# Gated cross-attention to a memory with residual and RMS normalisation

A Trainium2 kernel in raw Bass, and a series of changes to it. Each change is traced through the code, then its result is given.

The kernel projects blocks of 512 rows through `w_mem` into queries, takes softmax attention over `mem` per unit of 128 rows, then forms a sigmoid gate, adds the gated result to `x` and applies an RMS norm; the buffer widths fit `D` = 1024, `CT` = 4 and `MB` = 4. The sync queue issues the DMAs, the vector engine transposes and forms the low halves, the scalar engine forms the high halves and the exponentials, and the PE multiplies each high/low pair in three passes. Gate blocks, `x` blocks and weight items pass through `a_in` in the order of `HEAD`; queries, probabilities and attention outputs go through DRAM scratch. SBUF regions such as `F`, `R1`, `R2` and `R3` are reused by views from phase to phase. Only explicit semaphores order the engines, most waits naming a count computed from the unit, block or tile index.

## The inputs

The reference program's inputs, by name, type and shape:

~~~text
x: float32 [4, 1024, 1024]
ctx_1024: float32 [4, 2048, 512]
L0_xattn_W_mem: float32 [1024, 512]
L0_xattn_W_gate: float32 [1024, 2048]
L0_xattn_b_gate: float32 [1024]
L0_xattn_norm_w: float32 [1024]
~~~

## The kernel

This version passes the check below. Parts that the changes do not touch are left out, as marked.

~~~python
from contextlib import ExitStack
import concourse.bass as bass
from concourse import mybir
ALU = mybir.AluOpType
ACT = mybir.ActivationFunctionType
AX_X = mybir.AxisListType.X
F32 = mybir.dt.float32
F32R = mybir.dt.float32r
P = 128
NQ = 4
SQ = 32
BANK = 512
HI, LO = 0, 1
PASSES = ((HI, HI), (HI, LO), (LO, HI))
RMS_EPS = 1e-6
def build(nc, x, mem, w_mem, w_gate, b_gate, norm_w, out):
    NB, N, D = x.shape
    _, M, C = mem.shape
    ROWS = NB * N
    NBLK = ROWS // BANK
    NUNIT = ROWS // P
    UPB = N // P
    DT = D // P
    CT = C // P
    MB = M // BANK
    TPB = BANK // P
    DH = D // BANK
    GB = D // BANK
    CHX = D // NQ
    CHC = C // NQ
    SCALE = float(D) ** -0.5
# ... lines 32 to 34 left out
    q_dram = nc.dram_tensor("q_scratch", [NUNIT, P, CT * 2 * P], F32).ap()
    am_dram = nc.dram_tensor("am_scratch", [NUNIT, P, TPB * CHC], F32).ap()
    prob_dram = nc.dram_tensor("prob_scratch", [NUNIT, P, M], F32).ap()
    wg1_dram = nc.dram_tensor("wg1_scratch", [P, DT, D], F32).ap()
    wm_dram = nc.dram_tensor("wm_scratch", [P, CT, D], F32).ap()
    wc_dram = nc.dram_tensor("wc_scratch", [P, CT, D], F32).ap()
    with ExitStack() as ctx:
        def sb(name, shape, dt):
            return ctx.enter_context(nc.sbuf_tensor(name, shape, dt))
        def sem(name):
            return ctx.enter_context(nc.semaphore(name))
        KW = 256
# ... lines 47 to 49 left out
        F = sb("region_f", [P, 48 * KW], F32)
# ... lines 51 to 65 left out
        a_in = F[:, 0:16 * KW]
        a_tf = F[:, 16 * KW:32 * KW]
        a_wf = F[:, 32 * KW:48 * KW].rearrange("p (t c) -> p t c", t=DT)
        a_ef = F[:, 32 * KW:48 * KW]
        a_wc = prob[:].rearrange("p (c n) -> p c n", c=CT)
        b_mt = R1[:, :].rearrange("p (j h t m) -> p j h t m", j=MB, h=2, t=CT)
        b_mn = R2[:, :].rearrange("p (j h s c) -> p j h s c", j=MB, h=2, s=TPB)
        b_pt = R3[:, 0:16 * KW].rearrange("p (h k n) -> p h k n", h=2, k=MB * TPB)
        b_q = R3[:, 16 * KW:20 * KW].rearrange("p (c h n) -> p c h n", c=CT, h=2)
        b_in = [F[:, 8 * KW * s:8 * KW * (s + 1)] for s in range(4)]
        b_tf = [F[:, 4 * KW * s:4 * KW * (s + 1)] for s in (8, 9, 0, 1, 2, 3, 4, 5)]
        MN_SLOT = (3, 0, 1, 2)
        b_px = F[:, 40 * KW:48 * KW]
        c_wg1 = R1[:, :].rearrange("p (t h d) -> p t h d", t=DT, h=2)
        c_xl0 = c_wg1[:, DT - 1, LO]
        c_wc = R2[:, 0:32 * KW].rearrange("p (t h d) -> p t h d", t=CT, h=2)
        c_wm = R2[:, 32 * KW:64 * KW].rearrange("p (t h d) -> p t h d", t=CT, h=2)
        c_xt = [R3[:, 16 * KW:20 * KW], R3[:, 0:4 * KW]]
        c_at = [R3[:, 4 * KW:6 * KW], R3[:, 6 * KW:8 * KW]]
# ... lines 85 to 91 left out
        bank = [ctx.enter_context(nc.psum_tensor(f"bank{i}", [P, BANK], F32)) for i in range(7)]
# ... lines 93 to 100 left out
        xt_hi, xt_ready = sem("xt_hi"), sem("xt_ready")
        wt_stored = sem("wt_stored")
        q_half, q_done = sem("q_half"), sem("q_done")
        q_hi, q_ready = sem("q_hi"), sem("q_ready")
        wc_stored, q_stored = sem("wc_stored"), sem("q_stored")
        mt_loaded = [sem(f"mt_loaded{j}") for j in range(MB)]
        mn_loaded = [sem(f"mn_loaded{j}") for j in range(MB)]
        mt_t, mt_hi, mt_ready = sem("mt_t"), sem("mt_hi"), sem("mt_ready")
        mn_hi, mn_ready = sem("mn_hi"), sem("mn_ready")
        uq_loaded = sem("uq_loaded")
        s_done, max_done, max_all, neg_ready = sem("s_done"), sem("max_done"), sem("max_all"), sem("neg_ready")
        exp_done, sum_done, inv_done = sem("exp_done"), sem("sum_done"), sem("inv_done")
        p_stored = [sem(f"p_stored{j}") for j in range(MB)]
        px_loaded = sem("px_loaded")
        pt_t, pt_hi, pt_ready = sem("pt_t"), sem("pt_hi"), sem("pt_ready")
        av_done, am_ready, am_stored = sem("av_done"), sem("am_ready"), sem("am_stored")
        wg1_loaded = [sem(f"wg1_loaded{t}") for t in range(DT)]
        wcm_loaded = [sem(f"wcm_loaded{t}") for t in range(2 * CT)]
        wg1_hi, wg1_ready, wcm_hi, wcm_ready = sem("wg1_hi"), sem("wg1_ready"), sem("wcm_hi"), sem("wcm_ready")
        vec_loaded = sem("vec_loaded")
        xin_loaded, ain_loaded, xres_loaded = sem("xin_loaded"), sem("ain_loaded"), sem("xres_loaded")
        cx0_early_ready = sem("cx0_early_ready")
        cx_t, cx_hi, cx_ready, cx_used = sem("cx_t"), sem("cx_hi"), sem("cx_ready"), sem("cx_used")
        ca_t, ca_hi, ca_ready = sem("ca_t"), sem("ca_hi"), sem("ca_ready")
        z_done, z_biased, gate_done = sem("z_done"), sem("z_biased"), sem("gate_done")
        c_done, mul_done, fused_done = sem("c_done"), sem("mul_done"), sem("fused_done")
        sq_done, var_done, rstd_done = sem("sq_done"), sem("var_done"), sem("rstd_done")
        out_ready, out_stored = sem("out_ready"), sem("out_stored")
        HEAD = ("G0", "G1", "E0", "X0", "X1", "E1", "X2", "X3", "E2", "X4")
        HEAD_BLOCKS = tuple(name for name in HEAD if name[0] != "E")
        NHB = len(HEAD_BLOCKS)
        NHX = NHB - GB
        NBLOCKS = GB + NBLK
        def item_of_x(n):
            return n + len(HEAD) - NHX
        def load_quadrants(eng, dst, src, width, signal, part=(0, 1)):
            chunk = width // NQ
            lo, hi = chunk // part[1] * part[0], chunk // part[1] * (part[0] + 1)
            v = dst.rearrange("p (b f) -> p b f", f=chunk)
            for q in range(NQ):
                eng.dma_start(v[SQ * q:SQ * (q + 1), :, lo:hi],
                              src[:, chunk * q + lo:chunk * q + hi].rearrange("(b i) f -> i b f", i=SQ)
                              ).then_inc(signal, 16)
        def transpose_blocks(dst, src, tiles, part=(0, 1)):
            ts = slice(tiles // part[1] * part[0], tiles // part[1] * (part[0] + 1))
            return nc.vector.transpose(dst.rearrange("p (t b i) -> p t b i", t=tiles, i=SQ)[:, ts],
                                       src.rearrange("p (b t j) -> p t b j", t=tiles, j=SQ)[:, ts])
        def quarter_count(even, halves, q):
            return (even if q % 2 == 0 else halves), q // 2 + 1
        def quarter_tiles(q):
            return slice(DT // 4 * q, DT // 4 * (q + 1))
        def w_quarter(half, c):
            ts = slice(DT // 2 * half, DT // 2 * (half + 1))
            return (a_wf.rearrange("p t (q c j) -> p t c q j", q=NQ, j=SQ)[:, ts, c],
                    *(a_w[:, part, ts, P * c:P * (c + 1)].rearrange("p t (q j) -> p t q j", q=NQ)
                      for part in (HI, LO)))
        HPJ = 2
        MTS = MB * HPJ
        WG1_EARLY = 5
        MN_EARLY = 2
        def mt_half(part, h):
            w = BANK // HPJ
            return b_mt[:, h // HPJ, part, :, w * (h % HPJ):w * (h % HPJ + 1)]
        def tf_half(h):
            return b_tf[h].rearrange("p (t m) -> p t m", t=CT)
        def minus_hi(dst, src, hi):
            return nc.vector.tensor_tensor(dst, src, hi.bitcast(F32), ALU.subtract)
        block = ctx.enter_context(nc.Block())
        @block.sync
        def _(sp):
            for h in range(2):
# ... lines 172 to 175 left out
                load_quadrants(sp, a_in, w_gate[0:BANK, D:2 * D], D, g0_loaded[h], part=(h, 2))
            def load_item(name, n):
                sp.wait_ge(item_t, n)
                k = int(name[1])
                if name[0] == "G":
                    load_quadrants(sp, a_in, w_gate[BANK * k:BANK * (k + 1), D:2 * D], D, item_loaded)
                elif name[0] == "X":
                    load_quadrants(sp, a_in, x_rows[BANK * k:BANK * (k + 1), :], D, item_loaded)
                elif name == "E2":
                    load_quadrants(sp, a_in, w_mem, C, item_loaded)
                else:
                    load_quadrants(sp, a_in, w_gate[BANK * k:BANK * (k + 1), 0:D], D, item_loaded)
            def store_wt(e):
                sp.wait_ge(item_t, HEAD.index(f"E{e}") + 1)
                if e < 2:
                    sp.dma_start(wg1_dram[:, :, BANK * e:BANK * (e + 1)],
                                 a_ef.rearrange("p (t n) -> p t n", t=DT)).then_inc(wt_stored, 16)
                else:
                    sp.dma_start(wm_dram, a_ef.rearrange("p (t n) -> p t n", t=CT)).then_inc(wt_stored, 16)
            def store_wc(k):
                sp.wait_ge(q_ready, CT * (k + 1))
                sp.dma_start(wc_dram[:, :, BANK * k:BANK * (k + 1)], a_wc).then_inc(wc_stored, 16)
            def store_q(n):
                sp.wait_ge(q_ready, (n + (GB + 1)) * CT)
                sp.dma_start(q_dram[bass.ds(n * TPB, TPB)].rearrange("u p f -> p u f"),
                             a_q.bitcast(F32).rearrange("p u c h n -> p u (c h n)")).then_inc(q_stored, 16)
            load_item("G1", 1)
            load_item("E0", 2)
            load_item("X0", 3)
            store_wc(0)
            load_item("X1", 4)
            store_wt(0)
            store_wc(1)
            load_item("E1", 5)
            load_item("X2", 6)
            store_q(0)
            load_item("X3", 7)
            store_wt(1)
            store_q(1)
            load_item("E2", 8)
            load_item("X4", 9)
            store_q(2)
            store_wt(2)
            with sp.Fori(NHX, NBLK) as n:
                sp.wait_ge(item_t, n + item_of_x(0))
                load_quadrants(sp, a_in, x_rows[bass.ds(n * BANK, BANK), :], D, item_loaded)
                store_q(n - 2)
            def load_mt(b, j):
                load_quadrants(sp, b_in[j], mem[b, BANK * j:BANK * (j + 1), :], C, mt_loaded[j])
            def load_mn(b, j):
                v = b_in[MN_SLOT[j]].rearrange("p (s c) -> p s c", s=TPB)
                for q in range(NQ):
                    r = M // NQ * q + P * j
                    sp.dma_start(v[SQ * q:SQ * (q + 1)],
                                 mem[b, r:r + P, :].rearrange("(s i) c -> i s c", i=SQ)).then_inc(mn_loaded[j], 16)
            def load_q(unit):
                sp.dma_start(b_q.bitcast(F32).rearrange("p c h n -> p (c h n)"), q_dram[unit]).then_inc(uq_loaded, 16)
            def store_am(i):
                sp.wait_ge(am_ready, i + 1)
                v = am_dram[i].rearrange("(q i) (b c) -> b i q c", q=NQ, b=TPB)
                for b in range(TPB):
                    sp.dma_start(v[b], am_out[SQ * b:SQ * (b + 1), :].rearrange("i (q c) -> i q c", q=NQ)
                                 ).then_inc(am_stored, 16)
            sp.wait_ge(item_t, item_of_x(NBLK))
            load_mt(0, 0)
            load_mt(0, 1)
            store_q(NBLK - 2)
            sp.wait_ge(xt_ready, 2 * NBLOCKS)
            load_mt(0, 2)
            load_mt(0, 3)
            sp.wait_ge(q_stored, 16 * (NBLK - 1))
            load_q(0)
            store_q(NBLK - 1)
            def mn_slot_free(b, j):
                if j == 0:
                    sp.wait_ge(mt_t, b * MTS + MTS)
                else:
                    sp.wait_ge(mt_ready, b * MTS + HPJ * (j + 1))
            def exchange(unit, first=False):
                def there(j):
                    sp.wait_ge(exp_done, unit * MB + j + 1)
                    cols = slice(BANK * j, BANK * (j + 1))
                    sp.dma_start(prob_dram[unit, :, cols], prob[:, cols]).then_inc(p_stored[j], 16)
                def back(j):
                    sp.wait_ge(p_stored[j], (unit + 1) * 16)
                    if j == 0 and not first:
                        sp.wait_ge(pt_t, unit * MB)
                    sp.dma_start(b_px[SQ * j:SQ * (j + 1)].rearrange("i (b m) -> i b m", b=TPB),
                                 prob_dram[unit, :, BANK * j:BANK * (j + 1)].rearrange("(b i) m -> i b m", i=SQ)
                                 ).then_inc(px_loaded, 16)
                there(0)
                there(1)
                for j in range(2, MB):
                    there(j)
                    back(j - 2)
                back(MB - 2)
                back(MB - 1)
            sp.wait_ge(s_done, MB)
            load_q(1)
            mn_slot_free(0, 0)
            load_mn(0, 0)
            exchange(0, first=True)
            for j in range(1, MB):
                mn_slot_free(0, j)
                load_mn(0, j)
            def step_sp(i, unit_after_next=True, softmax=True):
                if unit_after_next:
                    sp.wait_ge(s_done, (i + 2) * MB)
                    load_q(i + 2)
                if softmax:
                    exchange(i + 1)
                store_am(i)
            def load_next_mt(b, j):
                sp.wait_ge(mn_ready, (b + 1) * MB)
                load_mt(b + 1, j)
            def load_next_mn(b, j):
                mn_slot_free(b + 1, j)
                load_mn(b + 1, j)
            sp.wait_ge(q_stored, 16 * NBLK)
            step_sp(0)
            with sp.Fori(0, NB - 1) as b:
# ... lines 297 to 302 left out
                load_next_mn(b, 0)
                sp.wait_ge(s_done, (b * UPB + 8) * MB)
                load_q(b * UPB + 8)
                exchange(b * UPB + 7)
# ... lines 307 to 311 left out
            LB = (NB - 1) * UPB
            sp.wait_ge(mn_ready, NB * MB)
            sp.wait_ge(wt_stored, 3 * 16)
            sp.wait_ge(wc_stored, GB * 16)
            load_quadrants(sp, c_xin, x_rows[0:P, :], D, xin_loaded)
            for u in range(1, 6):
                step_sp(LB + u)
                if u < 5:
                    for t in (2 * u - 2, 2 * u - 1):
                        sp.dma_start(f_wg1[t], wg1_dram[:, t]).then_inc(wg1_loaded[t], 16)
            exchange(NUNIT - 1)
            store_am(NUNIT - 2)
            for t in range(2 * CT):
                if t < 2 * CT - 1:
                    sp.wait_ge(wg1_ready, t + 2)
                else:
                    sp.wait_ge(pt_t, NUNIT * MB)
                sp.dma_start(f_wcm[t], (wc_dram if t < CT else wm_dram)[:, t % CT]).then_inc(wcm_loaded[t], 16)
            sp.dma_start(c_ain, am_dram[0]).then_inc(ain_loaded, 16)
            for j in range(MB):
                sp.wait_ge(p_stored[j], 16 * NUNIT)
            sp.dma_start(c_bias, b_gate.rearrange("(a d) -> a d", a=1).to_broadcast([P, D])).then_inc(vec_loaded, 16)
            sp.dma_start(c_nw, norm_w.rearrange("(a d) -> a d", a=1).to_broadcast([P, D])).then_inc(vec_loaded, 16)
            store_am(NUNIT - 1)
            def load_inputs(k):
                sp.wait_ge(cx_t, k)
                load_quadrants(sp, c_xin, x_rows[bass.ds(k * P, P), :], D, xin_loaded)
                sp.wait_ge(ca_t, k)
                sp.dma_start(c_ain, am_dram[k]).then_inc(ain_loaded, 16)
            def store_out(k):
                sp.wait_ge(out_ready, k + 1)
                sp.dma_start(out_rows[bass.ds(k * P, P), :], c_out).then_inc(out_stored, 16)
            def next_residual(k):
                sp.wait_ge(fused_done, k + 1)
                sp.dma_start(c_xres, x_rows[bass.ds(k * P + P, P), :]).then_inc(xres_loaded, 16)
            load_inputs(1)
            sp.wait_ge(wcm_ready, CT)
            sp.dma_start(c_xres, x_rows[0:P, :]).then_inc(xres_loaded, 16)
            sp.wait_ge(am_stored, 64 * NUNIT)
            with sp.Fori(0, NUNIT - 2) as k:
                load_inputs(k + 2)
# ... lines 353 to 356 left out
            for h in range(DH):
                sp.wait_ge(out_ready, NUNIT + h)
                cols = slice(BANK * h, BANK * (h + 1))
                sp.dma_start(out_rows[ROWS - P:ROWS, cols], c_out[:, cols]).then_inc(out_stored, 16)
            sp.wait_ge(out_stored, 16 * (NUNIT - 1 + DH))
        @block.gpsimd
        def _(pool):
            nc.gpsimd.memset(m_half[:], -0.5).then_inc(const_ready, 1)
            pool.wait_ge(const_ready, 1)
            with pool.Fori(0, NUNIT) as k:
                pool.wait_ge(var_done, k + 1)
                nc.gpsimd.tensor_tensor(rstd[:], mean_sq[:], m_half[:], ALU.pow).then_inc(rstd_done, 1)
        @block.scalar
        def _(act):
            def split_w(half):
                act.wait_ge(w_loaded[half], 16 * NQ)
                for c in range(CT):
                    src, hi, _ = w_quarter(half, c)
                    nc.scalar.copy(hi, src).then_inc(w_hi, 1)
            def split_half(half):
                n = DT // 2 * BANK
                nc.scalar.copy(a_xt[:, HI, DT // 2 * half:DT // 2 * (half + 1), :].rearrange("p t n -> p (t n)"),
                               a_tf[:, n * half:n * (half + 1)]).then_inc(xt_hi, 1)
            def evacuate_q(k, free):
                free()
                for c in range(CT):
                    act.wait_ge(q_done, k * CT + c + 1)
                    nc.scalar.copy(a_q[:, :, c, HI, :], bank[c][:].rearrange("p (u n) -> p u n", u=TPB)
                                   ).then_inc(q_hi, 1)
            def evacuate_wc(k):
                if k > 0:
                    act.wait_ge(wc_stored, 16 * k)
                for c in range(CT):
                    act.wait_ge(q_done, k * CT + c + 1)
                    nc.scalar.copy(a_wc[:, c], bank[c][:]).then_inc(q_ready, 1)
            def split_quarter(q):
                signal, _ = quarter_count(x0_even_hi, xt_hi, q)
                nc.scalar.copy(a_xt[:, HI, quarter_tiles(q), :],
                               a_tf.rearrange("p (t n) -> p t n", t=DT)[:, quarter_tiles(q)]).then_inc(signal, 1)
# ... lines 396 to 422 left out
            def mt_split(b, halves):
                for h in halves:
                    act.wait_ge(mt_t, b * MTS + h + 1)
                    nc.scalar.copy(mt_half(HI, h), tf_half(h)).then_inc(mt_hi, 1)
            def mn_split(b, j):
                act.wait_ge(mn_loaded[j], (b + 1) * (16 * NQ))
                nc.scalar.copy(b_mn[:, j, HI].rearrange("p s c -> p (s c)"), b_in[MN_SLOT[j]]).then_inc(mn_hi, 1)
            def exps(unit, stored=True):
                act.wait_ge(neg_ready, unit + 1)
                if stored:
                    for j in range(MB):
                        act.wait_ge(p_stored[j], unit * 16)
                for j in range(MB):
                    nc.scalar.activation(prob[:, BANK * j:BANK * (j + 1)], bank[j][:], ACT.Exp, bias=neg_max[:],
                                         scale=SCALE, accum_out=sum_part[:, j:j + 1]).then_inc(exp_done, 1)
            def wg1_split(tiles):
                for t in tiles:
                    act.wait_ge(wg1_loaded[t], 16)
                    nc.scalar.copy(c_wg1[:, t, HI], f_wg1[t]).then_inc(wg1_hi, 1)
            def step_act(i, mn_of=None, mt_of=None, mn_next=None, softmax=True, first=False, weights=False):
# ... lines 443 to 452 left out
                if mt_of is not None:
                    act.wait_ge(s_done, (mt_of * UPB) * MB)
                    mt_split(mt_of, range(0, MTS // 2))
                if weights:
                    act.wait_ge(s_done, NUNIT * MB)
                    wg1_split(range(0, DT // 2))
                    act.wait_ge(cx_t, 1)
# ... lines 460 to 467 left out
                if mn_next is not None:
                    for g in range(MN_EARLY):
                        act.wait_ge(av_done, (mn_next * UPB - 1) * MB + g + 1)
                        mn_split(mn_next, g)
            mt_split(0, range(0, MTS // 2))
            evacuate_q(NBLOCKS - 1, lambda: act.wait_ge(q_stored, 16 * (NBLK - 1)))
            mt_split(0, range(MTS // 2, MTS))
            exps(0, stored=False)
# ... lines 476 to 483 left out
            LB = (NB - 1) * UPB
# ... lines 485 to 488 left out
            def split_x(k):
                act.wait_ge(cx_t, k + 1)
                nc.scalar.copy(c_xt[HI], c_xtf).then_inc(cx_hi, 1)
            def split_am(k):
                act.wait_ge(ca_t, k + 1)
                nc.scalar.copy(c_at[HI], c_atf).then_inc(ca_hi, 1)
            def unit_act(k, following=True):
                if following:
                    act.wait_ge(cx_used, k + 1)
                    split_x(k + 1)
                for h in range(DH):
                    act.wait_ge(z_biased, k * DH + h + 1)
                    v = c_z[:, BANK * h:BANK * (h + 1)]
                    nc.scalar.activation(v, v, ACT.Sigmoid).then_inc(gate_done, 1)
                if following:
                    act.wait_ge(c_done, k * DH + DH)
                    split_am(k + 1)
            def wcm_tile(part, t):
                return (c_wc if t < CT else c_wm)[:, t % CT, part]
            for t in range(2 * CT):
                act.wait_ge(av_done, (NUNIT - 1) * MB + t // 2 + 1)
                act.wait_ge(wcm_loaded[t], 16)
                nc.scalar.copy(wcm_tile(HI, t), f_wcm[t]).then_inc(wcm_hi, 1)
            split_am(0)
            with act.Fori(0, NUNIT - 1) as k:
                unit_act(k)
            unit_act(NUNIT - 1, following=False)
        @block.vector
        def _(dve):
            def split_w(half):
                for c in range(CT):
                    dve.wait_ge(w_hi, half * CT + c + 1)
                    src, hi, lo = w_quarter(half, c)
                    minus_hi(lo, src, hi).then_inc(w_ready, 1)
            def transpose_item(count, dst=a_tf, tiles=DT):
                dve.wait_ge(item_loaded, (count - 1) * (16 * NQ))
                transpose_blocks(dst, a_in, tiles).then_inc(item_t, 1)
            def split_half(count, half):
                dve.wait_ge(xt_hi, count)
                n = DT // 2 * BANK
                sl = slice(DT // 2 * half, DT // 2 * (half + 1))
                minus_hi(a_xt[:, LO, sl, :].rearrange("p t n -> p (t n)"), a_tf[:, n * half:n * (half + 1)],
                         a_xt[:, HI, sl, :].rearrange("p t n -> p (t n)")).then_inc(xt_ready, 1)
            def evacuate_q(k, between=lambda c: None):
                for c in range(CT):
                    between(c)
                    dve.wait_ge(q_hi, (k - GB) * CT + c + 1)
                    minus_hi(a_q[:, :, c, LO, :], bank[c][:].rearrange("p (u n) -> p u n", u=TPB),
                             a_q[:, :, c, HI, :]).then_inc(q_ready, 1)
            def split_quarter(q):
                hi_signal, count = quarter_count(x0_even_hi, xt_hi, q)
                ready_signal, _ = quarter_count(x0_even_ready, xt_ready, q)
                dve.wait_ge(hi_signal, count)
                minus_hi(a_xt[:, LO, quarter_tiles(q), :],
                         a_tf.rearrange("p (t n) -> p t n", t=DT)[:, quarter_tiles(q)],
                         a_xt[:, HI, quarter_tiles(q), :]).then_inc(ready_signal, 1)
            for half in range(2):
                split_w(half)
                dve.wait_ge(g0_loaded[half], 16 * NQ)
                for q in (2 * half, 2 * half + 1):
                    transpose_blocks(a_tf, a_in, DT, part=(q, 4)).then_inc(g0_quarter_t if q < 3 else item_t, 1)
                for q in (2 * half, 2 * half + 1):
                    split_quarter(q)
# ... lines 552 to 575 left out
            def mt_transpose(b, h):
                dve.wait_ge(mt_loaded[h // HPJ], (b + 1) * (16 * NQ))
                if h >= 2:
                    dve.wait_ge(mt_t, b * MTS + h // HPJ * HPJ)
                rows = b_in[h // HPJ].rearrange("p (b t j) -> p t b j", t=CT, j=SQ)
                nb = BANK // SQ // HPJ
                nc.vector.transpose(tf_half(h).rearrange("p t (b i) -> p t b i", i=SQ),
                                    rows[:, :, nb * (h % HPJ):nb * (h % HPJ + 1)]).then_inc(mt_t, 1)
            def mt_split(b, h):
                dve.wait_ge(mt_hi, b * MTS + h + 1)
                minus_hi(mt_half(LO, h), tf_half(h), mt_half(HI, h)).then_inc(mt_ready, 1)
            def mn_split(b, j):
                dve.wait_ge(mn_hi, b * MB + j + 1)
                minus_hi(b_mn[:, j, LO].rearrange("p s c -> p (s c)"), b_in[MN_SLOT[j]],
                         b_mn[:, j, HI].rearrange("p s c -> p (s c)")).then_inc(mn_ready, 1)
            def block_max(unit, j):
                dve.wait_ge(s_done, unit * MB + j + 1)
                nc.vector.reduce_max(max_part[:, j:j + 1], bank[j][:], AX_X).then_inc(max_done, 1)
            def unit_max(unit):
                dve.wait_ge(max_done, unit * MB + MB)
                nc.vector.reduce_max(row_max[:], max_part[:], AX_X).then_inc(max_all, 1)
                dve.wait_ge(max_all, unit + 1)
                nc.vector.tensor_scalar(neg_max[:], row_max[:], -SCALE, None, ALU.mult).then_inc(neg_ready, 1)
            def unit_sum(unit):
                dve.wait_ge(exp_done, unit * MB + MB)
                nc.vector.reduce_sum(row_sum[:], sum_part[:], AX_X).then_inc(sum_done, 1)
            def unit_inverse(unit):
                dve.wait_ge(sum_done, unit + 1)
                nc.vector.reciprocal(row_inv[:], row_sum[:]).then_inc(inv_done, 1)
            def normalise_am(i, stored):
                dve.wait_ge(av_done, i * MB + MB)
                if stored:
                    dve.wait_ge(am_stored, i * 64)
                dve.wait_ge(inv_done, i + 1)
                nc.vector.tensor_scalar(am_out[:], ps_am[:], row_inv[:], None, ALU.mult).then_inc(am_ready, 1)
            def pt_transpose(i, g):
                if g >= 2:
                    dve.wait_ge(pt_ready, i * MB + g - 1)
                v = b_px.rearrange("p (b k j) -> p k b j", b=TPB, j=SQ)
                nc.vector.transpose(ps_t[g % 2][:].rearrange("p (k b i) -> p k b i", k=TPB, i=SQ),
                                    v[:, TPB * g:TPB * (g + 1)]).then_inc(pt_t, 1)
            def transpose_x(k):
                dve.wait_ge(xin_loaded, (k + 1) * (16 * NQ))
                transpose_blocks(c_xtf, c_xin, DT).then_inc(cx_t, 1)
            def split_wg1(tiles):
                for t in tiles:
                    dve.wait_ge(wg1_hi, t + 1)
                    minus_hi(c_wg1[:, t, LO], f_wg1[t], c_wg1[:, t, HI]).then_inc(wg1_ready, 1)
            def step_dve(i, mn_of=None, mt_ahead=None, mt_of=None, mn_next=None, softmax=True, stored=True,
                         weights=False, last=False):
                dve.wait_ge(px_loaded, (i + 1) * (16 * NQ))
                if stored:
                    dve.wait_ge(av_done, i * MB)
                pt_transpose(i, 0)
                for g in range(MB):
                    if g + 1 < MB:
                        pt_transpose(i, g + 1)
                    if softmax:
                        block_max(i + 1, g)
                    dve.wait_ge(pt_hi, i * MB + g + 1)
                    minus_hi(b_pt[:, LO, TPB * g:TPB * (g + 1), :].rearrange("p k n -> p (k n)"), ps_t[g % 2][:],
                             b_pt[:, HI, TPB * g:TPB * (g + 1), :].rearrange("p k n -> p (k n)")
                             ).then_inc(pt_ready, 1)
                    if mn_of is not None and (not stored or g >= MN_EARLY):
                        mn_split(mn_of, g)
                if softmax:
                    unit_max(i + 1)
                if mt_ahead is not None:
                    for h in mt_ahead[1]:
# ... lines 645 to 672 left out
            def transpose_rest(c):
                if c > 0:
                    mt_transpose(0, MTS // 2 + c - 1)
# ... lines 676 to 694 left out
            LB = (NB - 1) * UPB
# ... lines 696 to 698 left out
            def transpose_am(k):
                dve.wait_ge(ain_loaded, (k + 1) * 16)
                transpose_blocks(c_atf, c_ain, CT).then_inc(ca_t, 1)
            def split_x(k):
                dve.wait_ge(cx_hi, k + 1)
                minus_hi(c_xt[LO], c_xtf, c_xt[HI]).then_inc(cx_ready, 1)
            def split_am(k):
                dve.wait_ge(ca_hi, k + 1)
                minus_hi(c_at[LO], c_atf, c_at[HI]).then_inc(ca_ready, 1)
            def split_wcm(tiles):
                for t in tiles:
                    dve.wait_ge(wcm_hi, t + 1)
                    w = (c_wc if t < CT else c_wm)[:, t % CT]
                    minus_hi(w[:, LO], f_wcm[t], w[:, HI]).then_inc(wcm_ready, 1)
            step_dve(LB + 7, softmax=False, last=True)
            split_wg1(range(WG1_EARLY, DT - 1))
            late = slice(P * WG1_EARLY, P * DT)
            dve.wait_ge(av_done, (NUNIT - 1) * MB + MB // 2)
            minus_hi(c_xt[LO][:, late], c_xtf[:, late], c_xt[HI][:, late]).then_inc(cx_ready, 1)
            split_wg1(range(DT - 1, DT))
            split_wcm(range(0, CT))
            normalise_am(NUNIT - 1, stored=True)
            split_wcm(range(CT, 2 * CT))
            transpose_am(0)
            split_am(0)
            dve.wait_ge(vec_loaded, 32)
            def unit_dve(k, following=True, stored=True):
                if following:
                    dve.wait_ge(cx_ready, k + 1)
                    transpose_x(k + 1)
                    split_x(k + 1)
                for h in range(DH):
                    dve.wait_ge(z_done, k * DH + h + 1)
                    cols = slice(BANK * h, BANK * (h + 1))
                    nc.vector.tensor_tensor(c_z[:, cols], ps_z[h][:], c_bias[:, cols], ALU.add
                                            ).then_inc(z_biased, 1)
                if following:
                    dve.wait_ge(ca_ready, k + 1)
                    transpose_am(k + 1)
                for h in range(DH):
                    dve.wait_ge(gate_done, k * DH + h + 1)
                    dve.wait_ge(c_done, k * DH + h + 1)
                    if stored:
                        dve.wait_ge(out_ready, k)
                    cols = slice(BANK * h, BANK * (h + 1))
                    nc.vector.tensor_tensor(c_u[:, cols], ps_c[h][:], c_z[:, cols], ALU.mult).then_inc(mul_done, 1)
                if following:
                    split_am(k + 1)
                dve.wait_ge(mul_done, k * DH + DH)
                dve.wait_ge(xres_loaded, (k + 1) * 16)
                nc.vector.tensor_tensor(c_u, c_u, c_xres, ALU.add).then_inc(fused_done, 1)
                dve.wait_ge(fused_done, k + 1)
                nc.vector.tensor_tensor_reduce(out=c_sq, in0=c_u, in1=c_u, scale=1.0, scalar=0.0, op0=ALU.mult,
                                               op1=ALU.add, accum_out=sq_sum[:]).then_inc(sq_done, 1)
                dve.wait_ge(sq_done, k + 1)
                nc.vector.tensor_scalar(mean_sq[:], sq_sum[:], 1.0 / D, RMS_EPS, ALU.mult, ALU.add
                                        ).then_inc(var_done, 1)
                dve.wait_ge(rstd_done, k + 1)
                if stored:
                    dve.wait_ge(out_stored, k * 16)
                nc.vector.scalar_tensor_tensor(out=c_out, in0=c_u, scalar=rstd[:], in1=c_nw, op0=ALU.mult,
                                               op1=ALU.mult).then_inc(out_ready, 1)
# ... lines 761 to 795 left out
        def _(pe):
            def product(dst, lhs, rhs, first, last):
                for n, (a, b) in enumerate(PASSES):
                    mm = nc.tensor.matmul(dst, lhs(a), rhs(b), start=first and n == 0,
                                          stop=last and n == len(PASSES) - 1)
                return mm
            def block_q0():
                for q in range(4):
                    pe.wait_ge(*quarter_count(x0_even_ready, xt_ready, q))
                    for c in range(CT):
                        if q % 2 == 0:
                            pe.wait_ge(w_ready, CT * (q // 2) + c + 1)
                        for t in range(DT // 4 * q, DT // 4 * (q + 1)):
                            mm = product(bank[c][:], lambda a: a_w[:, a, t, P * c:P * (c + 1)],
                                         lambda b: a_xt[:, b, t, :], t == 0, t == DT - 1)
                        if q == 3:
                            mm.then_inc(q_done, 1)
                    if q == 1:
                        mm.then_inc(q_half, 1)
            def block_q(k):
                for half in range(2):
                    pe.wait_ge(xt_ready, k * 2 + half + 1)
                    for c in range(CT):
                        if half == 0:
                            pe.wait_ge(q_ready, (k - 1) * CT + c + 1)
                        tiles = range(DT // 2 * half, DT // 2 * (half + 1))
                        for t in tiles:
                            mm = product(bank[c][:], lambda a: a_w[:, a, t, P * c:P * (c + 1)],
                                         lambda b: a_xt[:, b, t, :], t == 0, t == DT - 1)
                        if half == 1:
                            mm.then_inc(q_done, 1)
                    if half == 0:
                        mm.then_inc(q_half, 1)
            block_q0()
            with pe.Fori(1, NBLOCKS) as k:
                block_q(k)
            def scores(unit, j):
                for t in range(CT):
                    mm = product(bank[j][:], lambda a: b_q[:, t, a, :], lambda b: b_mt[:, j, b, t, :],
                                 t == 0, t == CT - 1)
                mm.then_inc(s_done, 1)
            def step_pe(i, next_mt=None, own_mn=None, softmax=True, am_before=True, before_av=None):
                if softmax:
                    pe.wait_ge(uq_loaded, (i + 2) * 16)
                    for j in range(MB):
                        pe.wait_ge(exp_done, i * MB + j + 1)
                        if next_mt is not None:
                            pe.wait_ge(mt_ready, next_mt * MTS + HPJ * (j + 1))
                        scores(i + 1, j)
                if before_av is not None:
                    before_av()
                if am_before:
                    pe.wait_ge(am_ready, i)
                for g in range(MB):
                    pe.wait_ge(pt_ready, i * MB + g + 1)
                    if own_mn is not None:
                        pe.wait_ge(mn_ready, own_mn * MB + g + 1)
                    for s in range(TPB):
                        m = TPB * g + s
                        mm = product(ps_am[:], lambda a: b_pt[:, a, m, :], lambda b: b_mn[:, g, b, s, :],
                                     m == 0, m == MB * TPB - 1)
                    mm.then_inc(av_done, 1)
            pe.wait_ge(uq_loaded, 16)
            for j in range(MB):
                pe.wait_ge(q_ready, CT * (NBLOCKS - 1) + j + 1)
                pe.wait_ge(mt_ready, HPJ * (j + 1))
                scores(0, j)
            step_pe(0, own_mn=0, am_before=False)
            with pe.Fori(0, NB - 1) as b:
                with pe.Fori(1, 7) as u:
                    step_pe(b * UPB + u)
                step_pe(b * UPB + 7, next_mt=b + 1)
                step_pe(b * UPB + 8, own_mn=b + 1)
            LB = (NB - 1) * UPB
            with pe.Fori(1, 7) as u:
                step_pe(LB + u)
            def x_tile(a, t, first):
                return (c_xl0 if first and a == LO and t < WG1_EARLY else c_xt[a])[:, P * t:P * (t + 1)]
            def gate_x(tiles, first=False):
                for t in tiles:
                    if first:
                        pe.wait_ge(wg1_ready, t + 1)
                    for h in range(DH):
                        mm = product(ps_z[h][:], lambda a: x_tile(a, t, first),
                                     lambda b: c_wg1[:, t, b, BANK * h:BANK * (h + 1)], t == 0, False)
                return mm
            def gate_x_early():
                pe.wait_ge(exp_done, NUNIT * MB)
                pe.wait_ge(cx0_early_ready, 1)
                gate_x(range(WG1_EARLY), first=True)
            step_pe(LB + 7, softmax=False, before_av=gate_x_early)
            def am_tile(a, t):
                return c_at[a][:, P * t:P * (t + 1)]
            def unit_c(k, first=False):
                pe.wait_ge(cx_ready, k + 1)
                if first:
                    gate_x(range(WG1_EARLY, DT), first=True).then_inc(cx_used, 1)
                else:
                    pe.wait_ge(z_biased, k * DH)
                    gate_x(range(DT)).then_inc(cx_used, 1)
                pe.wait_ge(ca_ready, k + 1)
                if first:
                    pe.wait_ge(wcm_ready, CT)
                for h in range(DH):
                    for t in range(CT):
                        mm = product(ps_z[h][:], lambda a: am_tile(a, t),
                                     lambda b: c_wc[:, t, b, BANK * h:BANK * (h + 1)], False, t == CT - 1)
                    mm.then_inc(z_done, 1)
                if first:
                    pe.wait_ge(wcm_ready, 2 * CT)
                else:
                    pe.wait_ge(mul_done, k * DH)
                for h in range(DH):
                    for t in range(CT):
                        mm = product(ps_c[h][:], lambda a: am_tile(a, t),
                                     lambda b: c_wm[:, t, b, BANK * h:BANK * (h + 1)], t == 0, t == CT - 1)
                    mm.then_inc(c_done, 1)
            unit_c(0, first=True)
            with pe.Fori(1, NUNIT) as k:
                unit_c(k)
_INS = ["x", "ctx_1024", "L0_xattn_W_mem", "L0_xattn_W_gate", "L0_xattn_b_gate", "L0_xattn_norm_w"]
def kernel(**inputs):
# ... lines 918 to 923 left out
    for name in _INS:
        a = _np.ascontiguousarray(inputs[name])
        arrays[f"in_{name}"] = a
        args.append(nc.dram_tensor(f"in_{name}", a.shape, _mybir.dt.from_np(a.dtype), kind="ExternalInput").ap())
    shape = inputs["x"].shape
    out = nc.dram_tensor("out", shape, _mybir.dt.float32, kind="ExternalOutput").ap()
# ... lines 930 to 933 left out
~~~

## The check

Each version is built for the chip and then run in the instruction-level simulator with its race detector on. The run must end, and the outputs must be finite and agree with the reference within bounds. A version can fail by a data race (a PSUM bank conflict among them), a semaphore race, a deadlock, NaN or inf, wrong values, a read of memory that it has not written, or a refusal by the build. The simulator fills memory that was never written with NaN and refuses most reads of bytes that still belong to an earlier tile.

## Change 1, to the kernel above

~~~diff
--- before.py
+++ after.py
@@ -206,15 +206,15 @@
             load_item("X1", 4)
             store_wt(0)
             store_wc(1)
-            load_item("E1", 5)
-            load_item("X2", 6)
+            load_item("X2", 5)
             store_q(0)
+            load_item("E1", 6)
             load_item("X3", 7)
             store_wt(1)
             store_q(1)
-            load_item("E2", 8)
-            load_item("X4", 9)
+            load_item("X4", 8)
             store_q(2)
+            load_item("E2", 9)
             store_wt(2)
             with sp.Fori(NHX, NBLK) as n:
                 sp.wait_ge(item_t, n + item_of_x(0))
~~~

The change reorders the sync queue's head so that X2 is loaded before E1 and X4 before E2, with `store_q(0)` and `store_q(2)` now ahead of the E1 and E2 loads. Two things are to be checked: whether each item put into `a_in` is the one its consumer takes at that position of `HEAD`, and whether the waits in `store_q` and `store_wt` can be met where they now stand.

`HEAD` is unchanged: position 5 is E1, 6 is X2, 8 is E2 and 9 is X4. The diff touches only the sync queue, so the vector instructions stay the same. Each `load_item` adds 4 × 16 = 64 to `item_loaded`, and `transpose_item` at count 6 waits for 5 × 64. The fifth `load_item` is now X2, the sixth E1, the eighth X4 and the ninth E2.

So the sixth transpose, which `store_wt` identifies as E1 through `HEAD.index(f"E{e}") + 1` = 6, takes rows of `x`. `store_wt(1)` sends them to `wg1_dram` as gate weights, and `store_wt(2)` sends X4 data to `wm_dram`. The query blocks of X2 and X4 are built from weights in turn.

`store_q(0)` waits for `q_ready` 12 and `store_q(2)` for 20, three and five blocks of `CT` = 4; the items at those blocks' positions are loaded ahead of each wait. `store_wt(1)` needs `item_t` 6 behind a wait for 7, and `store_wt(2)` needs 9 behind a wait for 9. The waits do not compare contents, so swapped data flows into the output.

Verdict: it gives wrong values.

Result: the version gave wrong values.

~~~text
output 0 (4, 1024, 1024): relative error 1.313e+00 (under 2e-2 is asked for); farthest at (0, 592, 924): -6.15452766418457 for 5.448318958282471
~~~

## Change 2, to the kernel above

This one passes the check and is taken as given; later changes start from it.

~~~diff
--- before.py
+++ after.py
@@ -716,11 +716,11 @@
             dve.wait_ge(av_done, (NUNIT - 1) * MB + MB // 2)
             minus_hi(c_xt[LO][:, late], c_xtf[:, late], c_xt[HI][:, late]).then_inc(cx_ready, 1)
             split_wg1(range(DT - 1, DT))
+            transpose_am(0)
             split_wcm(range(0, CT))
+            split_am(0)
             normalise_am(NUNIT - 1, stored=True)
             split_wcm(range(CT, 2 * CT))
-            transpose_am(0)
-            split_am(0)
             dve.wait_ge(vec_loaded, 32)
             def unit_dve(k, following=True, stored=True):
                 if following:
@@ -829,12 +829,12 @@
             block_q0()
             with pe.Fori(1, NBLOCKS) as k:
                 block_q(k)
-            def scores(unit, j):
+            def scores(unit, j, q=b_q):
                 for t in range(CT):
-                    mm = product(bank[j][:], lambda a: b_q[:, t, a, :], lambda b: b_mt[:, j, b, t, :],
+                    mm = product(bank[j][:], lambda a: q[:, t, a, :], lambda b: b_mt[:, j, b, t, :],
                                  t == 0, t == CT - 1)
                 mm.then_inc(s_done, 1)
-            def step_pe(i, next_mt=None, own_mn=None, softmax=True, am_before=True, before_av=None):
+            def step_pe(i, next_mt=None, own_mn=None, softmax=True, am_before=True, before_av=None, q=b_q):
                 if softmax:
                     pe.wait_ge(uq_loaded, (i + 2) * 16)
                     for j in range(MB):
~~~

## Change 3, on top of change 2

~~~diff
--- before.py
+++ after.py
@@ -72,6 +72,7 @@
         b_mn = R2[:, :].rearrange("p (j h s c) -> p j h s c", j=MB, h=2, s=TPB)
         b_pt = R3[:, 0:16 * KW].rearrange("p (h k n) -> p h k n", h=2, k=MB * TPB)
         b_q = R3[:, 16 * KW:20 * KW].rearrange("p (c h n) -> p c h n", c=CT, h=2)
+        b_q1 = R3[:, 12 * KW:16 * KW].rearrange("p (c h n) -> p c h n", c=CT, h=2)
         b_in = [F[:, 8 * KW * s:8 * KW * (s + 1)] for s in range(4)]
         b_tf = [F[:, 4 * KW * s:4 * KW * (s + 1)] for s in (8, 9, 0, 1, 2, 3, 4, 5)]
         MN_SLOT = (3, 0, 1, 2)
@@ -126,7 +127,7 @@
         c_done, mul_done, fused_done = sem("c_done"), sem("mul_done"), sem("fused_done")
         sq_done, var_done, rstd_done = sem("sq_done"), sem("var_done"), sem("rstd_done")
         out_ready, out_stored = sem("out_ready"), sem("out_stored")
-        HEAD = ("G0", "G1", "E0", "X0", "X1", "E1", "X2", "X3", "E2", "X4")
+        HEAD = ("G0", "G1", "X0", "E0", "X1", "X2", "E1", "X3", "X4", "E2")
         HEAD_BLOCKS = tuple(name for name in HEAD if name[0] != "E")
         NHB = len(HEAD_BLOCKS)
         NHX = NHB - GB
@@ -200,21 +201,21 @@
                 sp.dma_start(q_dram[bass.ds(n * TPB, TPB)].rearrange("u p f -> p u f"),
                              a_q.bitcast(F32).rearrange("p u c h n -> p u (c h n)")).then_inc(q_stored, 16)
             load_item("G1", 1)
-            load_item("E0", 2)
-            load_item("X0", 3)
+            load_item("X0", 2)
+            load_item("E0", 3)
             store_wc(0)
             load_item("X1", 4)
             store_wt(0)
             store_wc(1)
-            load_item("E1", 5)
-            load_item("X2", 6)
+            load_item("X2", 5)
             store_q(0)
+            load_item("E1", 6)
             load_item("X3", 7)
             store_wt(1)
             store_q(1)
-            load_item("E2", 8)
-            load_item("X4", 9)
+            load_item("X4", 8)
             store_q(2)
+            load_item("E2", 9)
             store_wt(2)
             with sp.Fori(NHX, NBLK) as n:
                 sp.wait_ge(item_t, n + item_of_x(0))
@@ -228,8 +229,8 @@
                     r = M // NQ * q + P * j
                     sp.dma_start(v[SQ * q:SQ * (q + 1)],
                                  mem[b, r:r + P, :].rearrange("(s i) c -> i s c", i=SQ)).then_inc(mn_loaded[j], 16)
-            def load_q(unit):
-                sp.dma_start(b_q.bitcast(F32).rearrange("p c h n -> p (c h n)"), q_dram[unit]).then_inc(uq_loaded, 16)
+            def load_q(unit, dst=b_q):
+                sp.dma_start(dst.bitcast(F32).rearrange("p c h n -> p (c h n)"), q_dram[unit]).then_inc(uq_loaded, 16)
             def store_am(i):
                 sp.wait_ge(am_ready, i + 1)
                 v = am_dram[i].rearrange("(q i) (b c) -> b i q c", q=NQ, b=TPB)
@@ -245,6 +246,7 @@
             load_mt(0, 3)
             sp.wait_ge(q_stored, 16 * (NBLK - 1))
             load_q(0)
+            load_q(1, b_q1)
             store_q(NBLK - 1)
             def mn_slot_free(b, j):
                 if j == 0:
@@ -270,8 +272,6 @@
                     back(j - 2)
                 back(MB - 2)
                 back(MB - 1)
-            sp.wait_ge(s_done, MB)
-            load_q(1)
             mn_slot_free(0, 0)
             load_mn(0, 0)
             exchange(0, first=True)
@@ -320,6 +320,8 @@
                     for t in (2 * u - 2, 2 * u - 1):
                         sp.dma_start(f_wg1[t], wg1_dram[:, t]).then_inc(wg1_loaded[t], 16)
             exchange(NUNIT - 1)
+            sp.wait_ge(wg1_ready, 1)
+            sp.dma_start(c_ain, am_dram[0]).then_inc(ain_loaded, 16)
             store_am(NUNIT - 2)
             for t in range(2 * CT):
                 if t < 2 * CT - 1:
@@ -327,7 +329,6 @@
                 else:
                     sp.wait_ge(pt_t, NUNIT * MB)
                 sp.dma_start(f_wcm[t], (wc_dram if t < CT else wm_dram)[:, t % CT]).then_inc(wcm_loaded[t], 16)
-            sp.dma_start(c_ain, am_dram[0]).then_inc(ain_loaded, 16)
             for j in range(MB):
                 sp.wait_ge(p_stored[j], 16 * NUNIT)
             sp.dma_start(c_bias, b_gate.rearrange("(a d) -> a d", a=1).to_broadcast([P, D])).then_inc(vec_loaded, 16)
@@ -506,10 +507,12 @@
             def wcm_tile(part, t):
                 return (c_wc if t < CT else c_wm)[:, t % CT, part]
             for t in range(2 * CT):
+                if t == CT:
+                    act.wait_ge(av_done, NUNIT * MB)
+                    split_am(0)
                 act.wait_ge(av_done, (NUNIT - 1) * MB + t // 2 + 1)
                 act.wait_ge(wcm_loaded[t], 16)
                 nc.scalar.copy(wcm_tile(HI, t), f_wcm[t]).then_inc(wcm_hi, 1)
-            split_am(0)
             with act.Fori(0, NUNIT - 1) as k:
                 unit_act(k)
             unit_act(NUNIT - 1, following=False)
@@ -632,6 +635,8 @@
                         pt_transpose(i, g + 1)
                     if softmax:
                         block_max(i + 1, g)
+                    if not stored and g == MB // 2:
+                        dve.wait_ge(s_done, 2 * MB)
                     dve.wait_ge(pt_hi, i * MB + g + 1)
                     minus_hi(b_pt[:, LO, TPB * g:TPB * (g + 1), :].rearrange("p k n -> p (k n)"), ps_t[g % 2][:],
                              b_pt[:, HI, TPB * g:TPB * (g + 1), :].rearrange("p k n -> p (k n)")
@@ -841,7 +846,7 @@
                         pe.wait_ge(exp_done, i * MB + j + 1)
                         if next_mt is not None:
                             pe.wait_ge(mt_ready, next_mt * MTS + HPJ * (j + 1))
-                        scores(i + 1, j)
+                        scores(i + 1, j, q)
                 if before_av is not None:
                     before_av()
                 if am_before:
@@ -860,7 +865,7 @@
                 pe.wait_ge(q_ready, CT * (NBLOCKS - 1) + j + 1)
                 pe.wait_ge(mt_ready, HPJ * (j + 1))
                 scores(0, j)
-            step_pe(0, own_mn=0, am_before=False)
+            step_pe(0, own_mn=0, am_before=False, q=b_q1)
             with pe.Fori(0, NB - 1) as b:
                 with pe.Fori(1, 7) as u:
                     step_pe(b * UPB + u)
~~~

The change reorders the head items, loads unit 1's queries into `b_q1` directly after `load_q(0)`, scores unit 1 from there, and moves the first `c_ain` load and scalar `split_am(0)` earlier. Two things are to be checked: whether `uq_loaded` at 16 guarantees that `b_q` has fully landed, and whether the `s_done` wait in `step_dve` keeps `b_pt` writes off `b_q1` until its last read.

`load_q(0)` writes `b_q` and the next line, `load_q(1, b_q1)`, writes `b_q1`. No wait separates them, and both use `.then_inc(uq_loaded, 16)`, so the semaphore goes from 0 to 32 with two DMAs in flight. The PE's first wait on it is `pe.wait_ge(uq_loaded, 16)`, ahead of `scores(0, j)`, which reads `b_q`. By the Trainium skill's DMA page, the 16 is made of separate engine increments, and completion is not FIFO per issuing engine. The second load can supply part of the 16, so the PE may read `b_q` before unit 0's queries have landed.

`b_q1` covers `b_pt`'s `LO` slots 8 to 15, written by `minus_hi` at `g` = 2 and 3. Only `step_pe(0, own_mn=0, am_before=False, q=b_q1)` reads it, behind a wait for 32, which needs both loads. Its four `scores` raise `s_done` from 4 to 8, and with `stored` false the vector queue waits for `2 * MB` = 8 ahead of the write at `g` = 2. That order holds; the count of 16 remains ambiguous.

Verdict: it fails with a semaphore race.

Result: the version failed with a semaphore race.

~~~text
SemaphoreRace: PE (I-2980) waits for semaphore $134 uq_loaded >= 16, which can be met by SP (I-196) (incremented it to 16) and also by SP (I-197) (incremented it to 32): on hardware the wait may pass after either.
~~~

## Change 4, on top of change 2

~~~diff
--- before.py
+++ after.py
@@ -72,6 +72,7 @@
         b_mn = R2[:, :].rearrange("p (j h s c) -> p j h s c", j=MB, h=2, s=TPB)
         b_pt = R3[:, 0:16 * KW].rearrange("p (h k n) -> p h k n", h=2, k=MB * TPB)
         b_q = R3[:, 16 * KW:20 * KW].rearrange("p (c h n) -> p c h n", c=CT, h=2)
+        b_q1 = R3[:, 12 * KW:16 * KW].rearrange("p (c h n) -> p c h n", c=CT, h=2)
         b_in = [F[:, 8 * KW * s:8 * KW * (s + 1)] for s in range(4)]
         b_tf = [F[:, 4 * KW * s:4 * KW * (s + 1)] for s in (8, 9, 0, 1, 2, 3, 4, 5)]
         MN_SLOT = (3, 0, 1, 2)
@@ -107,7 +108,7 @@
         mn_loaded = [sem(f"mn_loaded{j}") for j in range(MB)]
         mt_t, mt_hi, mt_ready = sem("mt_t"), sem("mt_hi"), sem("mt_ready")
         mn_hi, mn_ready = sem("mn_hi"), sem("mn_ready")
-        uq_loaded = sem("uq_loaded")
+        uq_loaded, q1_loaded = sem("uq_loaded"), sem("q1_loaded")
         s_done, max_done, max_all, neg_ready = sem("s_done"), sem("max_done"), sem("max_all"), sem("neg_ready")
         exp_done, sum_done, inv_done = sem("exp_done"), sem("sum_done"), sem("inv_done")
         p_stored = [sem(f"p_stored{j}") for j in range(MB)]
@@ -126,7 +127,7 @@
         c_done, mul_done, fused_done = sem("c_done"), sem("mul_done"), sem("fused_done")
         sq_done, var_done, rstd_done = sem("sq_done"), sem("var_done"), sem("rstd_done")
         out_ready, out_stored = sem("out_ready"), sem("out_stored")
-        HEAD = ("G0", "G1", "E0", "X0", "X1", "E1", "X2", "X3", "E2", "X4")
+        HEAD = ("G0", "G1", "X0", "E0", "X1", "X2", "E1", "X3", "X4", "E2")
         HEAD_BLOCKS = tuple(name for name in HEAD if name[0] != "E")
         NHB = len(HEAD_BLOCKS)
         NHX = NHB - GB
@@ -200,21 +201,21 @@
                 sp.dma_start(q_dram[bass.ds(n * TPB, TPB)].rearrange("u p f -> p u f"),
                              a_q.bitcast(F32).rearrange("p u c h n -> p u (c h n)")).then_inc(q_stored, 16)
             load_item("G1", 1)
-            load_item("E0", 2)
-            load_item("X0", 3)
+            load_item("X0", 2)
+            load_item("E0", 3)
             store_wc(0)
             load_item("X1", 4)
             store_wt(0)
             store_wc(1)
-            load_item("E1", 5)
-            load_item("X2", 6)
+            load_item("X2", 5)
             store_q(0)
+            load_item("E1", 6)
             load_item("X3", 7)
             store_wt(1)
             store_q(1)
-            load_item("E2", 8)
-            load_item("X4", 9)
+            load_item("X4", 8)
             store_q(2)
+            load_item("E2", 9)
             store_wt(2)
             with sp.Fori(NHX, NBLK) as n:
                 sp.wait_ge(item_t, n + item_of_x(0))
@@ -228,8 +229,8 @@
                     r = M // NQ * q + P * j
                     sp.dma_start(v[SQ * q:SQ * (q + 1)],
                                  mem[b, r:r + P, :].rearrange("(s i) c -> i s c", i=SQ)).then_inc(mn_loaded[j], 16)
-            def load_q(unit):
-                sp.dma_start(b_q.bitcast(F32).rearrange("p c h n -> p (c h n)"), q_dram[unit]).then_inc(uq_loaded, 16)
+            def load_q(unit, dst=b_q, signal=uq_loaded):
+                sp.dma_start(dst.bitcast(F32).rearrange("p c h n -> p (c h n)"), q_dram[unit]).then_inc(signal, 16)
             def store_am(i):
                 sp.wait_ge(am_ready, i + 1)
                 v = am_dram[i].rearrange("(q i) (b c) -> b i q c", q=NQ, b=TPB)
@@ -245,6 +246,7 @@
             load_mt(0, 3)
             sp.wait_ge(q_stored, 16 * (NBLK - 1))
             load_q(0)
+            load_q(1, b_q1, q1_loaded)
             store_q(NBLK - 1)
             def mn_slot_free(b, j):
                 if j == 0:
@@ -270,8 +272,6 @@
                     back(j - 2)
                 back(MB - 2)
                 back(MB - 1)
-            sp.wait_ge(s_done, MB)
-            load_q(1)
             mn_slot_free(0, 0)
             load_mn(0, 0)
             exchange(0, first=True)
@@ -320,6 +320,8 @@
                     for t in (2 * u - 2, 2 * u - 1):
                         sp.dma_start(f_wg1[t], wg1_dram[:, t]).then_inc(wg1_loaded[t], 16)
             exchange(NUNIT - 1)
+            sp.wait_ge(wg1_ready, 1)
+            sp.dma_start(c_ain, am_dram[0]).then_inc(ain_loaded, 16)
             store_am(NUNIT - 2)
             for t in range(2 * CT):
                 if t < 2 * CT - 1:
@@ -327,7 +329,6 @@
                 else:
                     sp.wait_ge(pt_t, NUNIT * MB)
                 sp.dma_start(f_wcm[t], (wc_dram if t < CT else wm_dram)[:, t % CT]).then_inc(wcm_loaded[t], 16)
-            sp.dma_start(c_ain, am_dram[0]).then_inc(ain_loaded, 16)
             for j in range(MB):
                 sp.wait_ge(p_stored[j], 16 * NUNIT)
             sp.dma_start(c_bias, b_gate.rearrange("(a d) -> a d", a=1).to_broadcast([P, D])).then_inc(vec_loaded, 16)
@@ -506,10 +507,12 @@
             def wcm_tile(part, t):
                 return (c_wc if t < CT else c_wm)[:, t % CT, part]
             for t in range(2 * CT):
+                if t == CT:
+                    act.wait_ge(av_done, NUNIT * MB)
+                    split_am(0)
                 act.wait_ge(av_done, (NUNIT - 1) * MB + t // 2 + 1)
                 act.wait_ge(wcm_loaded[t], 16)
                 nc.scalar.copy(wcm_tile(HI, t), f_wcm[t]).then_inc(wcm_hi, 1)
-            split_am(0)
             with act.Fori(0, NUNIT - 1) as k:
                 unit_act(k)
             unit_act(NUNIT - 1, following=False)
@@ -632,6 +635,8 @@
                         pt_transpose(i, g + 1)
                     if softmax:
                         block_max(i + 1, g)
+                    if not stored and g == MB // 2:
+                        dve.wait_ge(s_done, 2 * MB)
                     dve.wait_ge(pt_hi, i * MB + g + 1)
                     minus_hi(b_pt[:, LO, TPB * g:TPB * (g + 1), :].rearrange("p k n -> p (k n)"), ps_t[g % 2][:],
                              b_pt[:, HI, TPB * g:TPB * (g + 1), :].rearrange("p k n -> p (k n)")
@@ -836,7 +841,10 @@
                 mm.then_inc(s_done, 1)
             def step_pe(i, next_mt=None, own_mn=None, softmax=True, am_before=True, before_av=None, q=b_q):
                 if softmax:
-                    pe.wait_ge(uq_loaded, (i + 2) * 16)
+                    if q is b_q1:
+                        pe.wait_ge(q1_loaded, 16)
+                    else:
+                        pe.wait_ge(uq_loaded, (i + 1) * 16)
                     for j in range(MB):
                         pe.wait_ge(exp_done, i * MB + j + 1)
                         if next_mt is not None:
~~~

The change reorders the head items, loads unit 1's queries into `b_q1` under `q1_loaded`, makes `step_pe` choose its load wait by `q`, and moves the first `c_ain` load and scalar `split_am(0)` earlier. Two things are to be checked: whether `b_pt` writes stay off `b_q1` while its contents are needed, and whether `step_pe(0)` waits for and reads the buffer holding unit 1's queries.

`b_q1` covers `b_pt`'s `LO` slots 8 to 15, written at `g` = 2 and 3. Its load and the later stores in `exchange(0, first=True)` each span 128 partitions, hence 16 engines on one queue. The Trainium skill's DMA page says a semaphore increment lands only after every earlier write of its engine, so `p_stored[j]` at 16 covers the load. `back` waits for that, and `step_dve` waits for `px_loaded`, so the `b_pt` writes follow the landing. No printed call reads `b_q1`, so no needed contents are overwritten.

`step_pe(0, own_mn=0, am_before=False)` leaves `q` at `b_q`. The test `q is b_q1` is false, and the wait is `uq_loaded` ≥ 16, already met by `load_q(0)`. `scores(i + 1, j)` passes no `q` and reads `b_q`. The next load into `b_q` is `load_q(2)` in `step_sp(0)`, behind `s_done` ≥ 8, which counts these very scores.

So `scores(1, j)` multiplies unit 0's queries. Unit 2 is right: its load brings `uq_loaded` to 32, which `step_pe(1)` awaits. Rows 128 to 255 get the attention of rows 0 to 127.

Verdict: it gives wrong values.

Result: the version gave wrong values.

~~~text
output 0 (4, 1024, 1024): relative error 2.490e-02 (under 2e-2 is asked for); farthest at (0, 157, 1020): 0.672315239906311 for 2.2368712425231934
~~~
